# Attention block followed by a top-two mixture-of-experts block

A Trainium2 kernel in raw Bass, and a series of changes to it. Each change is traced through the code, then its result is given.

The kernel normalises 4096 tokens, projects them to queries, keys and values, runs softmax attention over 32 units of eight chunks each, and then sends each token to two of eight experts and adds the weighted results to a residual. Each engine runs its own instruction stream, and `attention` and `experts` give the tensor, scalar and vector engines the same software-pipelined step order. In attention the tensor engine computes scores two units ahead for the maxima and one set for the Exp, using rotating banks of `ps`, while bank 7 is shared by `onT_ps`, `s_ps` and `mT_ps`. The scalar engine takes the Exps and copies results out of PSUM, the vector engine reduces maxima, normalises and routes, and the sync and pool engines issue loads, stores and scatters. Explicit semaphore counts order all of them.

## The inputs

The reference program's inputs, by name, type and shape:

~~~text
L0_attn_x: float32 [16, 256, 128]
L0_attn_w_q: float32 [128, 128]
L0_attn_w_k: float32 [8, 128]
L0_attn_w_v: float32 [8, 128]
L0_attn_w_out: float32 [128, 128]
L0_attn_softmax_scale: float32 [1]
L0_ffn_norm_scale: float32 [128]
L0_ffn_gate_w: float32 [128, 8]
L0_ffn_gate_b: float32 [8]
L0_ffn_mlp1_w: float32 [8, 128, 512]
L0_ffn_mlp1_b: float32 [8, 512]
L0_ffn_mlp2_w: float32 [8, 256, 128]
L0_ffn_mlp2_b: float32 [8, 128]
~~~

## The kernel

This version passes the check below. Parts that the changes do not touch are left out, as marked.

~~~python
from contextlib import ExitStack
import numpy as np
import concourse.bass as bass
from concourse import mybir
from concourse.alu_op_type import AluOpType as ALU
ACT = mybir.ActivationFunctionType
F32 = mybir.dt.float32
BF16 = mybir.dt.bfloat16
I32 = mybir.dt.int32
AX = mybir.AxisListType.X
P = 128
B, S, D = 16, 256, 128
HEADS = 16
DK = D // HEADS
TOKENS = B * S
TILES = TOKENS // P
GROUPS = TILES // 4
E, INNER, TOPK = 8, 256, 2
LIMIT, ALPHA, EPS = 7.0, 1.702, 1e-5
UNITS = 2 * B
HU = HEADS // 2
UCOLS = HU * S
CH = 8
KROWS = 9 * DK
MROW = 96
SORTED = TOPK * TOKENS // P + E
PAIRS = SORTED // 2
ROW = D + 4
BIG = 3.0e38
def replicated(ap, times, at):
    dims = [list(d) for d in ap.ap]
    return bass.AP(ap.tensor, ap.offset, dims[:at] + [[0, times]] + dims[at:])
def await_ge(eng, semaphore, value, passed):
    eng.wait_ge(semaphore, value)
    if not isinstance(value, int):
        eng.sem_inc(passed, 1)
def build(nc, x, wq, w24, wout, nscale, gate_b, w1, b1, w2, b2, scale, out):
    ctx = ExitStack()
    with ctx:
        def sb(name, shape, dt=F32):
            return ctx.enter_context(nc.sbuf_tensor(name, shape, dt))
        def sem(name):
            return ctx.enter_context(nc.semaphore(name))
        q_dram = nc.dram_tensor("q_dram", [B, 3, P, S], BF16, kind="Internal").ap()
        bias_dram = nc.dram_tensor("bias_dram", [3, E * 2 * INNER + E * D], BF16, kind="Internal").ap()
        sorted_dram = nc.dram_tensor("sorted_dram", [SORTED * P, ROW], F32, kind="Internal").ap()
        y_dram = nc.dram_tensor("y_dram", [TOPK * TOKENS + SORTED * P, D], F32, kind="Internal").ap()
# ... lines 48 to 130 left out
        dest_i = sb("dest_i", [P, 4, 2], I32)
        yb = q_all[:, :].rearrange("p (a t c) -> p a t c", a=4, t=4)
        fb = qs[:, :, :].rearrange("p i c -> p (i c)").bitcast(F32).rearrange("p (a t d) -> p a t d", a=8, t=4)
        ps = ctx.enter_context(nc.psum_tensor("ps", [P, 8, 512], F32))
        ex_bank = [ps[:, 0, :], ps[:, 1, :], ps[:, 5, :]]
        mx_bank = [ps[:, 2, :], ps[:, 3, :], ps[:, 6, :]]
        BANKS = ((0, 1, 2, 0, 1, 2, 0, 1), (2, 0, 1, 2, 0, 1, 2, 1))
        pv_bank = ps[:, 4, :]
        onT_ps, s_ps = ps[:, 7, 0:S], ps[:, 7, 0:2 * D]
        mT_ps = ps[:, 7, S:S + S // 2].bitcast(BF16)[0:3 * HU, :]
        names = """x_in0 x_in1 x_in2 x_in3 wp_in w_in w2_in w1_in w24_ok pad_in ident_ok krow_in const_in stat var_ok std_ok ms_ok rms_ok xn_ok xT_ps xT_sb q_ps q_sb kv_ps kv_sb
            krow_ok kst_ps kst_sb v_ok bias_ok bias_w bias_r dve ones_in
            qpart q_w0 q_w1 qs_in0 qs_in1 qs_in2 qs_in3 km_in0 km_in1 ke_in0 ke_in1 v_in0 v_in1
            max_ps max_ok mpart mT_ps mT_sb m_in0 m_in1 exp_ps exp_ok pv_ok oT_sb oT_ps inv_ok on_ok onT_ps onT_sb
            s_ps s_ok oh_ok rank_ps rank_sb e_ok e_exp route_ok prow pool_row scat0 scat1
            xs_in0 xs_in1 xs_in2 xs_in3 xsT_ps xsT_sb h_ps g_ok l_ok th_ok gt_ok hid_ok hT_ps hT_sb y_ps y_ok dest_ok p_ok y_out0 y_out1 y_out2 y_out3
            yb_in0 yb_in1 yb_in2 yb_in3 f_ok fth_ok fy_ok silu_ok so_ok o_ok out_done pool_passed sp_passed pe_passed""".split()
        m = {n: sem(n) for n in names}
        q_w = [m["q_w0"], m["q_w1"]]
        qs_in = [m[f"qs_in{i}"] for i in range(4)]
        km_in, ke_in, v_in = ([m[f"{n}_in{i}"] for i in range(2)] for n in ("km", "ke", "v"))
        m_in = [m["m_in0"], m["m_in1"]]
        xs_in = [m[f"xs_in{i}"] for i in range(4)]
        yb_in = [m[f"yb_in{i}"] for i in range(4)]
        scat = [m["scat0"], m["scat1"]]
        y_out = [m[f"y_out{i}"] for i in range(4)]
        x_in = [m[f"x_in{i}"] for i in range(4)]
        N_WP, N_W = 4, 5
        TURN_O_AT, PROJECT_AT, TURN_M_AT, TURN_ON_AT, VALUES_AT = 1, 1, 3, 7, (6, 7)
        EVAC_S_AT, EVAC_M_AT, EVAC_ON_AT = 2, 3, 7
        NORM_AT = 2
        QT = TILES // 4
        def f_of(g):
            return fb[:, g % 4, :, :]
        def attention(eng, step):
            for u in range(-2, 4):
                step(u, u)
            with eng.Fori(1, UNITS // 4 - 1) as it:
                for r in range(4):
                    step(4 * it + r, 4 + r)
            for u in range(UNITS - 4, UNITS):
                step(u, u)
        def last_and_first(attend, expert):
            for i in range(3):
                attend(UNITS + i, UNITS + i)
                expert(i - 1, i - 1)
        def experts(eng, step):
            for q in range(2, 8):
                step(q, q)
            with eng.Fori(2, PAIRS // 4 - 1) as it:
                for r in range(4):
                    step(4 * it + r, 8 + r)
            for q in range(PAIRS - 4, PAIRS + 2):
                step(q, q)
        block = ctx.enter_context(nc.Block())
        @block.sync
        def _(sp):
            xv = x.rearrange("(t p) d -> p t d", p=P)
            for h in range(4):
                sp.dma_start(x_all[:, QT * h:QT * h + QT, :], xv[:, QT * h:QT * h + QT, :]).then_inc(x_in[h], 16)
            def load_q(u, n, g, gn):
                await_ge(sp, q_w[gn % 2], 32 * (g // 2) + 32, m["sp_passed"])
                if n >= 4:
                    await_ge(sp, m["exp_ps"], CH * (u - 3), m["sp_passed"])
                src = q_dram[bass.ds(2 * g + (n % 4) // 2, 1)].rearrange("a i (d h) s -> (a i d) (h s)", d=DK)
                src = src[:, (n % 2) * UCOLS:(n % 2 + 1) * UCOLS]
                sp.dma_start(qs[0:KROWS, n % 4, :], replicated(src, 3, 0)).then_inc(qs_in[n % 4], 16)
            def load_k(dst, b, s):
                sp.dma_start(dst, k_stack[:, bass.ds(b * S, S)]).then_inc(s, 16)
            def load_v(b, n):
                sp.dma_start(v_use[:, n % 2, :, :], v_all[:, bass.ds(2 * b, 2), :]).then_inc(v_in[n % 2], 16)
            await_ge(sp, m["ones_in"], 1, m["sp_passed"])
            for u in range(3):
                load_q(u, u, 0, 0)
            await_ge(sp, m["kst_sb"], 1, m["sp_passed"])
            await_ge(sp, m["v_ok"], 1, m["sp_passed"])
            load_k(k_max[:, 0, :], 0, km_in[0])
            load_k(k_max[:, 1, :], 1, km_in[1])
            load_k(k_exp[:, 0, :], 0, ke_in[0])
            load_v(0, 0)
            def load_early(n):
                if n < 4:
# ... lines 213 to 215 left out
                    sp.dma_start(sorted_dram.rearrange("(t p) c -> p t c", p=P)[:, at:at + SORTED // 4, :],
                                 replicated(pad_row[:, :], SORTED // 4, 1)).then_inc(m["pad_in"], 16)
                else:
                    if n == 4:
                        sp.dma_start(w2_sb[:, :], w2).then_inc(m["w2_in"], 16)
# ... lines 221 to 224 left out
            def turn(u, n):
                if n >= 0:
                    loads(u, n)
                if -1 <= n <= UNITS - 2:
                    await_ge(sp, m["mT_sb"], u + 2, m["sp_passed"])
                    sp.dma_start(qs[MROW:MROW + 3, (n + 1) % 4, :], m_T[:, (n + 1) % 2, :]
                                 ).then_inc(m_in[(n + 1) % 2], 16)
            def loads(u, n):
                if n + 3 < UNITS:
                    load_q(u + 3, n + 3, (u - n % 4) // 4 + (n % 4 + 3) // 4, n // 4 + (n % 4 + 3) // 4)
                if n % 2 == 0 and n // 2 + 2 < B:
                    await_ge(sp, m["max_ps"], CH * (u + 2), m["sp_passed"])
                    if n < 4:
                        sp.wait_ge(m["kst_sb"], 4)
                    load_k(k_max[:, (n // 2) % 2, :], (u - n % 2) // 2 + 2, km_in[(n // 2) % 2])
                if n % 2 == 0 and n // 2 + 1 < B:
                    if n >= 2:
                        await_ge(sp, m["exp_ps"], CH * u, m["sp_passed"])
                    load_k(k_exp[:, (n // 2 + 1) % 2, :], (u - n % 2) // 2 + 1, ke_in[(n // 2 + 1) % 2])
                if n % 2 == 1 and n // 2 + 1 < B:
                    if n >= 3:
                        await_ge(sp, m["pv_ok"], u - 1, m["sp_passed"])
                    else:
                        sp.wait_ge(m["v_ok"], 2)
# ... lines 249 to 263 left out
            with sp.Fori(1, 3) as it:
                for r in range(8):
                    turn(8 * it + r, 8 + r)
            for u in range(24, UNITS):
                turn(u, u)
            await_ge(sp, scat[0], 8 * TOPK * TILES, m["sp_passed"])
            await_ge(sp, scat[1], 8 * TOPK * TILES, m["sp_passed"])
            def load_sorted(q, n):
                if n >= 4:
                    await_ge(sp, m["xsT_ps"], q - 3, m["sp_passed"])
                    await_ge(sp, m["p_ok"], q - 3, m["sp_passed"])
                    await_ge(sp, m["dest_ok"], 3 * (q - 3), m["sp_passed"])
                sp.dma_start(xs[:, n % 4, :, :],
                             sorted_dram[bass.ds(q * 2 * P, 2 * P), :].rearrange("(t p) c -> p t c", p=P)
                             ).then_inc(xs_in[n % 4], 16)
            for q in range(4):
                load_sorted(q, q)
            with sp.Fori(1, PAIRS // 4) as it:
                for r in range(4):
                    load_sorted(4 * it + r, 4 + r)
            for r in range(4):
                await_ge(sp, y_out[r], 4 * SORTED, m["sp_passed"])
            yv = y_dram[0:TOPK * TOKENS, :].rearrange("(t p k) d -> p t (k d)", p=P, k=TOPK)
            ov = out.rearrange("(t p) d -> p t d", p=P)
            for g in range(4):
                sp.dma_start(yb[:, g, :, :], yv[:, 4 * g:4 * g + 4, :]).then_inc(yb_in[g], 16)
            for g in range(GROUPS):
                await_ge(sp, m["o_ok"], g + 1, m["sp_passed"])
                sp.dma_start(ov[:, 4 * g:4 * g + 4, :], x_all[:, 4 * g:4 * g + 4, :]).then_inc(m["out_done"], 16)
                if g + 4 < GROUPS:
                    sp.dma_start(yb[:, g, :, :], yv[:, 4 * g + 16:4 * g + 20, :]).then_inc(yb_in[g], 16)
            await_ge(sp, m["out_done"], 16 * GROUPS, m["sp_passed"])
        @block.gpsimd
        def _(pool):
            gp = nc.gpsimd
            count = [0]
            def link(ins):
                count[0] += 1
                ins.then_inc(m["prow"], 1)
                await_ge(pool, m["prow"], count[0], m["pool_passed"])
            link(gp.memset(ones_f[:, :], 1.0))
            link(gp.affine_select(out=ident[:, :], in_=ones_f[:, :], compare_op=ALU.is_equal, fill=0.0, base=0,
                                  pattern=[[-1, P]], channel_multiplier=1))
# ... lines 307 to 349 left out
            PER = 6
            def scatter(t, n):
                r = n % 2
                done = PER * t
                if n >= 2:
                    await_ge(pool, scat[r], 32 * ((t - r) // 2), m["pool_passed"])
                gp.tensor_copy(r_col[:, r, :], lnb[:, 1, bass.ds(t, 1)]).then_inc(m["pool_row"], 1)
                gp.tensor_tensor(t_raw[:, r, :], xn_all[:, bass.ds(t, 1), :].rearrange("p a d -> p (a d)"),
                                 ns_row[:, :], ALU.mult).then_inc(m["pool_row"], 1)
                gp.tensor_copy(pos_st[:, r, :], pos_i[:, bass.ds(t, 1), :].rearrange("p a k -> p (a k)")
                               ).then_inc(m["pool_row"], 1)
# ... lines 361 to 376 left out
            await_ge(pool, m["pad_in"], 64, m["pool_passed"])
            await_ge(pool, m["w_in"], 16 * N_W, m["pool_passed"])
            for t in range(4):
                scatter(t, t)
# ... lines 381 to 400 left out
            def send(q, n):
                r = n % 4
                await_ge(pool, m["y_ok"], 2 * q + 2, m["pool_passed"])
                for t in range(2):
                    gp.indirect_dma_start(out=y_dram, out_offset=bass.IndirectOffsetOnAxis(ap=dest_i[:, r, t:t + 1], axis=0),
                                          in_=ys[:, r, t, :], in_offset=None).then_inc(y_out[r], 16)
# ... lines 407 to 415 left out
            for q in range(PAIRS - 2, PAIRS):
                send(q, q)
            for g in range(GROUPS):
                await_ge(pool, m["so_ok"], g + 1, m["pool_passed"])
                gp.tensor_tensor(x_all[:, 4 * g:4 * g + 4, :], x_all[:, 4 * g:4 * g + 4, :], f_of(g), ALU.add
                                 ).then_inc(m["o_ok"], 1)
        @block.scalar
        def _(act):
            sc = nc.scalar
            projections = (
                (ns_col[:, :], nscale.rearrange("(d a) -> d a", a=1)),
                (w24_sb[:, :], w24), (wq_sb[:, :], wq),
                (sc_col[:, :], scale.rearrange("(a d) -> a d", a=1).to_broadcast([P, 1])),
            )
            others = (
                (bias_in[:, 0:32], b1.rearrange("(p c) -> p c", p=P)),
                (bias_in[:, 32:40], b2.rearrange("(p c) -> p c", p=P)),
                (ns_row[:, :], nscale.rearrange("(a d) -> a d", a=1).to_broadcast([P, D])),
                (gb_row[:, :], gate_b.rearrange("(a d) -> a d", a=1).to_broadcast([P, E])),
                (wout_sb[:, :], wout),
            )
            for dst, src in projections:
                act.dma_start(dst, src).then_inc(m["wp_in"], 16)
            for dst, src in others:
                act.dma_start(dst, src).then_inc(m["w_in"], 16)
            def deviation(h):
                act.wait_ge(m["var_ok"], h + 1)
                sc.activation(lnb[:, 3, QT * h:QT * h + QT], lnb[:, 2, QT * h:QT * h + QT], ACT.Sqrt
                              ).then_inc(m["std_ok"], 1)
            def evac_xT(g):
                act.wait_ge(m["xT_ps"], g + 1)
                if g >= 2:
                    act.wait_ge(m["kv_ps"], g - 1)
                sc.activation(xnT[:, g % 2, :], ps[:, g % 2, :], ACT.Copy).then_inc(m["xT_sb"], 1)
            def evac_q(g):
                act.wait_ge(m["q_ps"], g + 1)
                sc.activation(q_all[:, g * 512:(g + 1) * 512], ps[:, 2 + g % 2, :], ACT.Identity,
                              scale=sc_col[:, 0:1]).then_inc(m["q_sb"], 1)
            def evac_kv(g):
                act.wait_ge(m["kv_ps"], g + 1)
                sc.activation(kvg[:, 4 * g:4 * g + 4, :], ps[:, 4 + g % 2, 0:96].rearrange("p (t c) -> p t c", t=4),
                              ACT.Copy).then_inc(m["kv_sb"], 1)
            def evac_kst(i):
                act.wait_ge(m["kst_ps"], i + 1)
                sc.activation(k_stack[:, i * 1024:(i + 1) * 1024], ps[:, 6 + i % 2, :].bitcast(BF16),
                              ACT.Copy).then_inc(m["kst_sb"], 1)
            deviation(0)
            deviation(1)
            act.wait_ge(m["wp_in"], 16 * N_WP)
            for g in range(GROUPS + 1):
                if g < GROUPS:
                    evac_xT(g)
                if g >= 1:
                    evac_q(g - 1)
                    evac_kv(g - 1)
                if g in (1, 2):
                    deviation(g + 1)
                if g == 6:
                    evac_kst(0)
                    evac_kst(1)
            evac_kst(2)
            evac_kst(3)
            act.wait_ge(m["ms_ok"], 1)
            sc.activation(lnb[:, 5, :], lnb[:, 4, :], ACT.Sqrt).then_inc(m["rms_ok"], 1)
            act.wait_ge(m["e_ok"], 1)
            sc.activation(rs[:, 5, :], rs[:, 4, :], ACT.Exp).then_inc(m["e_exp"], 1)
            def step(u, n):
                if 0 <= n < UNITS:
                    between(u, n)
                    for k in range(CH):
                        act.wait_ge(m["exp_ps"], CH * u + k + 1)
                        if k == 0 and n >= 2:
                            act.wait_ge(m["pv_ok"], u - 1)
                        sc.activation(probs[:, n % 2, k, :], ex_bank[BANKS[n % 2][k]], ACT.Exp).then_inc(m["exp_ok"], 1)
                        if k == EVAC_S_AT:
                            evac_s(u, n)
                        if k == EVAC_M_AT and n <= UNITS - 2:
                            evac_m(u, n)
                        if k == EVAC_ON_AT:
                            evac_on(u, n)
                else:
                    evac_s(u, n)
                    between(u, n)
                    if -1 <= n <= UNITS - 2:
                        evac_m(u, n)
                    evac_on(u, n)
            def between(u, n):
                if 0 <= n - 2 < UNITS:
                    act.wait_ge(m["pv_ok"], u - 1)
                    if n - 2 >= 2:
                        act.wait_ge(m["oT_ps"], u - 3)
                    sc.activation(o_T[:, n % 2, :], pv_bank, ACT.Copy).then_inc(m["oT_sb"], 1)
            def evac_m(u, n):
                act.wait_ge(m["mT_ps"], u + 2)
                if n + 1 >= 2:
                    act.wait_ge(m_in[(n + 1) % 2], 16 * ((u + 1 - (n + 1) % 2) // 2))
                sc.activation(m_T[:, (n + 1) % 2, :], mT_ps, ACT.Copy
                              ).then_inc(m["mT_sb"], 1)
            def evac_on(u, n):
                if n % 2 == 1 and 0 <= n - 3 < UNITS:
                    act.wait_ge(m["onT_ps"], (u - 1) // 2)
                    sc.activation(o_nT[:, :], onT_ps, ACT.Copy).then_inc(m["onT_sb"], 1)
            def evac_s(u, n):
                if n % 2 == 0 and 0 <= n - 4 < UNITS:
                    act.wait_ge(m["s_ps"], (u - 2) // 2)
                    if n == 4:
                        act.wait_ge(m["route_ok"], 1)
                    sc.activation(s_all[:, bass.ds(u - 4, 2), :], s_ps.rearrange("p (t d) -> p t d", t=2),
                                  ACT.Copy, scale=0.5).then_inc(m["s_ok"], 1)
            attention(act, step)
            def expert(q, n):
                if 0 <= n - 2 < PAIRS:
                    act.wait_ge(m["hT_ps"], q - 1)
                    if n - 2 >= 1:
                        act.wait_ge(m["y_ps"], q - 2)
                    sc.activation(hT, ps[:, 5, :], ACT.Copy, scale=0.5).then_inc(m["hT_sb"], 1)
                if 0 <= n + 1 < PAIRS:
                    act.wait_ge(m["xsT_ps"], q + 2)
                    if n == -1:
                        act.wait_ge(m["pv_ok"], UNITS - 1)
                    if n + 1 >= 2:
                        act.wait_ge(m["h_ps"], q)
                    sc.activation(xT[:, (n + 1) % 2, :], ps[:, 6, 0:256], ACT.Copy).then_inc(m["xsT_sb"], 1)
                if 0 <= n < PAIRS:
                    act.wait_ge(m["g_ok"], q + 1)
                    if n >= 2:
                        act.wait_ge(m["gt_ok"], q - 1)
                    sc.activation(th[:, n % 2, :], glu[:, n % 2, :], ACT.Tanh, scale=ALPHA / 2).then_inc(m["th_ok"], 1)
                if 0 <= n - 2 < PAIRS:
                    act.wait_ge(m["y_ps"], q - 1)
                    act.wait_ge(m["p_ok"], q - 1)
                    if n - 2 >= 4:
                        act.wait_ge(y_out[(n - 2) % 4], 32 * ((q - 2 - (n - 2) % 4) // 4))
                    for t in range(2):
                        sc.activation(ys[:, (n - 2) % 4, t, :], ps[:, 4, t * D:(t + 1) * D], ACT.Identity,
                                      scale=p_st[:, (n - 2) % 4, t:t + 1]).then_inc(m["y_ok"], 1)
            last_and_first(step, expert)
            experts(act, expert)
            for g in range(GROUPS):
                act.wait_ge(m["f_ok"], g + 1)
                sc.activation(fb[:, 4 + g % 4, :, :], f_of(g), ACT.Tanh, scale=0.5).then_inc(m["fth_ok"], 1)
        @block.tensor
        def _(pe):
# ... lines 559 to 561 left out
            pe.wait_ge(m["wp_in"], 16 * N_WP)
            def turn_keys(i):
                pe.wait_ge(m["krow_ok"], i // 2 + 1)
                if i >= 2:
                    pe.wait_ge(m["kst_sb"], i - 1)
                for t in range(8):
                    last = te.transpose(ps[:, 6 + i % 2, :].bitcast(BF16)[:, t * P:(t + 1) * P],
                                        k_rows[:, 8 * i + t, :], ident_b[:, :])
                last.then_inc(m["kst_ps"], 1)
# ... lines 571 to 594 left out
            pe.wait_ge(m["const_in"], 2)
            pe.wait_ge(m["w_in"], 16 * N_W)
            pe.wait_ge(m["kv_sb"], GROUPS)
            pe.wait_ge(m["kst_sb"], 4)
            pe.wait_ge(m["q_sb"], GROUPS)
            pe.wait_ge(m["xT_sb"], GROUPS)
            def chunks_since(n, k):
                return 1 + (BANKS[1 - n % 2] + BANKS[n % 2][:k])[::-1].index(BANKS[n % 2][k])
            def scores_exp(u, n, k):
                tt, j = k // 4, k % 4
                if k == 0:
                    pe.wait_ge(m_in[n % 2], 16 * ((u - n % 2) // 2) + 16)
                    pe.wait_ge(ke_in[(n // 2) % 2], 16 * ((u - n % 4) // 4) + 16)
                bank, since = BANKS[n % 2][k], chunks_since(n, k)
                if n > 0 or k >= since:
                    pe.wait_ge(m["exp_ok"], CH * u + k - since + 1)
                te.matmul(ex_bank[bank], k_exp[:, (n // 2) % 2, tt * P:(tt + 1) * P],
                          qs[:, n % 4, j * 512:(j + 1) * 512], start=True, stop=True).then_inc(m["exp_ps"], 1)
            def scores_max(u, n, k):
                st, j = k // 4, k % 4
                if k == 0:
                    pe.wait_ge(qs_in[n % 4], 16 * ((u - n % 4) // 4) + 16)
                    pe.wait_ge(km_in[(n // 2) % 2], 16 * ((u - n % 4) // 4) + 16)
                bank, since = BANKS[n % 2][k], chunks_since(n, k)
                if n > 0 or k >= since:
                    pe.wait_ge(m["max_ok"], CH * u + k - since + 1)
                for e in range(2):
                    at = (2 * j + e) * S + st * P
                    last = te.matmul(mx_bank[bank][:, e * S:(e + 1) * S], qs[0:MROW, n % 4, at:at + P],
                                     k_max[0:MROW, (n // 2) % 2, :], start=True, stop=True)
                last.then_inc(m["max_ps"], 1)
            def values(v, n, tt):
                if tt == 0:
                    pe.wait_ge(m["exp_ok"], CH * v + CH)
                    pe.wait_ge(v_in[(n // 2) % 2], 16 * ((v - n % 4) // 4) + 16)
                    if n >= 1:
                        pe.wait_ge(m["on_ok"], 2 * v)
                    if n == 0:
                        pe.wait_ge(m["rank_sb"], 1)
                for j in range(4):
                    last = te.matmul(pv_bank[32 * j:32 * j + 32, :], v_use[:, (n // 2) % 2, tt, :],
                                     probs[:, n % 2, 4 * tt + j, :], start=(tt == 0), stop=(tt == 1))
                if tt == 1:
                    last.then_inc(m["pv_ok"], 1)
            def turn_m(u, n):
                if not -1 <= n <= UNITS - 2:
                    return
                pe.wait_ge(m["mpart"], 5 * (u + 2))
                if n % 2 == 0 and n >= 4:
                    pe.wait_ge(m["s_ok"], (u - 2) // 2)
                elif n >= 0:
                    pe.wait_ge(m["mT_sb"], u + 1)
                for st in range(2):
                    last = te.transpose(mT_ps[:, st * P:(st + 1) * P],
                                        m_parts[:, (n + 1) % 2, st, :, :].rearrange("p i h -> p (i h)"), ident_b[:, :])
                last.then_inc(m["mT_ps"], 1)
            def ranks():
                pe.wait_ge(m["oh_ok"], 1)
                te.matmul(pv_bank[:, 0:256], before[:, :], oh_b[:, :], start=True, stop=True)
                te.matmul(pv_bank[:, 256:512], ones_b[:, :], oh_b[:, :], start=True, stop=True
                          ).then_inc(m["rank_ps"], 1)
            def turn_o(u, n):
                if 0 <= n - 2 < UNITS:
                    pe.wait_ge(m["oT_sb"], u - 1)
                    for i in range(4):
                        last = te.transpose(pv_bank[:, i * P:(i + 1) * P], o_T[:, n % 2, i * P:(i + 1) * P], ident[:, :])
                    last.then_inc(m["oT_ps"], 1)
            def turn_on(u, n):
                if n % 2 == 1 and 0 <= n - 3 < UNITS:
                    pe.wait_ge(m["on_ok"], 2 * (u - 1))
                    pe.wait_ge(m["mT_sb"], (u + 2) if n <= UNITS - 2 else UNITS)
                    for st in range(2):
                        last = te.transpose(onT_ps[:, st * P:(st + 1) * P], o_n[:, st, :], ident[:, :])
                    last.then_inc(m["onT_ps"], 1)
            def project(u, n):
                if n % 2 == 0 and 0 <= n - 4 < UNITS:
                    pe.wait_ge(m["onT_sb"], (u - 2) // 2)
                    for st in range(2):
                        last = te.matmul(s_ps[:, st * D:(st + 1) * D], o_nT[:, st * P:(st + 1) * P], wout_sb[:, :],
                                         start=True, stop=True)
                    last.then_inc(m["s_ps"], 1)
            def step(u, n):
                for k in range(CH):
                    if 0 <= n < UNITS:
                        scores_exp(u, n, k)
                    if n + 2 < UNITS:
                        scores_max(u + 2, n + 2, k)
                    if k == PROJECT_AT:
                        project(u, n)
                    if k == TURN_O_AT:
                        turn_o(u, n)
                    if k == 2 and n == 1:
                        ranks()
                    if k == TURN_M_AT:
                        turn_m(u, n)
                    if k == TURN_ON_AT:
                        turn_on(u, n)
                    if k in VALUES_AT and 0 <= n - 1 < UNITS:
                        values(u - 1, n - 1, VALUES_AT.index(k))
            attention(pe, step)
            packed = [None, None]
            def expert(q, n):
                if n == -1:
                    pe.wait_ge(m["max_ok"], CH * UNITS)
                if n == 0:
                    pe.wait_ge(m["exp_ok"], CH * UNITS)
                    pe.wait_ge(m["bias_r"], 16)
                    pe.wait_ge(m["w1_in"], 64)
                    pe.wait_ge(m["w2_in"], 16)
                if n == 2:
                    pe.wait_ge(m["on_ok"], 2 * UNITS)
                if n >= 0 and n % 4 == 0:
                    for h in range(2):
                        if h == 1 or n < PAIRS:
                            packed[h] = pe.value_load(eid_i[0:1, h, bass.ds((q - n % 4) // 4, 1)],
                                                      min_val=0, max_val=8 ** 8 - 1)
                if 0 <= n - 2 < PAIRS:
                    r = n % 2
                    pe.wait_ge(m["hid_ok"], q - 1)
                    if n - 2 >= 1:
                        pe.wait_ge(m["hT_sb"], q - 2)
                    for i in range(4):
                        last = te.transpose(ps[:, 5, i * P:(i + 1) * P], hid[:, r, i * P:(i + 1) * P], ident[:, :])
                    last.then_inc(m["hT_ps"], 1)
                if 0 <= n + 1 < PAIRS:
                    pe.wait_ge(xs_in[(n + 1) % 4], 16 * ((q + 1 - (n + 1) % 4) // 4) + 16)
                    if n + 1 >= 1:
                        pe.wait_ge(m["xsT_sb"], q + 1)
                    for t in range(2):
                        last = te.transpose(ps[:, 6, t * P:(t + 1) * P], xs[:, (n + 1) % 4, t, 0:D], ident[:, :])
                    last.then_inc(m["xsT_ps"], 1)
                if 0 <= n < PAIRS:
                    if n >= 2:
                        pe.wait_ge(m["l_ok"], q - 1)
                    await_ge(pe, m["xsT_sb"], q + 1, m["pe_passed"])
                    for t in range(2):
                        e = pe.snap((packed[0] >> (3 * (2 * (n % 4) + t))) & (E - 1))
                        bank = ps[:, 2 * (n % 2) + t, :]
                        te.matmul(bank, ones_b[0:3, :], bias_rows[:, bass.ds(e * 2 * INNER, 2 * INNER)], start=True, stop=False)
                        last = te.matmul(bank, xT[:, n % 2, t * P:(t + 1) * P], w1_sb[:, bass.ds(e * 2 * INNER, 2 * INNER)],
                                         start=False, stop=True)
                    last.then_inc(m["h_ps"], 1)
                if 0 <= n - 2 < PAIRS:
                    if n - 2 >= 1:
                        pe.wait_ge(m["y_ok"], 2 * (q - 2))
                    await_ge(pe, m["hT_sb"], q - 1, m["pe_passed"])
                    for t in range(2):
                        e = pe.snap((packed[1] >> (3 * (2 * (n % 4) + t))) & (E - 1))
                        yt = ps[:, 4, t * D:(t + 1) * D]
                        te.matmul(yt, ones_b[0:3, :], bias_rows[:, bass.ds(e * D + E * 2 * INNER, D)], start=True, stop=False)
                        for c in range(2):
                            last = te.matmul(yt, hT[:, (2 * t + c) * P:(2 * t + c + 1) * P],
                                             w2_sb[:, bass.ds(e * 2 * D + c * D, D)], start=False, stop=(c == 1))
                    last.then_inc(m["y_ps"], 1)
# ... lines 749 to 751 left out
        def _(dve):
            ve = nc.vector
            count = [0]
            def link(ins):
                count[0] += 1
                ins.then_inc(m["dve"], 1)
                dve.wait_ge(m["dve"], count[0])
            def statistics(h):
                dve.wait_ge(x_in[h], 16)
                for t in range(QT * h, QT * h + QT):
                    last = ve.bn_stats(st6[:, t, :], x_all[:, t, :])
                last.then_inc(m["stat"], 1)
                dve.wait_ge(m["stat"], 2 * h + 1)
                for t in range(QT * h, QT * h + QT):
                    last = ve.bn_aggr(mv[:, t, :], st6[:, t, :])
                last.then_inc(m["stat"], 1)
                dve.wait_ge(m["stat"], 2 * h + 2)
                ve.tensor_scalar(lnb[:, 2, QT * h:QT * h + QT], mv[:, QT * h:QT * h + QT, 1], EPS, None, ALU.add
                                 ).then_inc(m["var_ok"], 1)
            def norm(h):
                dve.wait_ge(m["std_ok"], h + 1)
                link(ve.reciprocal(lnb[:, 0, QT * h:QT * h + QT], lnb[:, 3, QT * h:QT * h + QT]))
                for t in range(QT * h, QT * h + QT):
                    ve.tensor_scalar(xn_all[:, t, :], x_all[:, t, :], mv[:, t, 0:1], lnb[:, 0, t:t + 1],
                                     ALU.subtract, ALU.mult).then_inc(m["xn_ok"], 1)
            def key_rows(h):
                a, b = 16 * h, 16 * h + 16
                dve.wait_ge(m["kv_sb"], 4 * h + 4)
                kf = kvg[:, a:b, E:E + DK]
                link(ve.tensor_copy(k_p[:, 0, a:b, :], kf))
                link(ve.tensor_tensor(k_rest[:, 0, a:b, :], kf, k_p[:, 0, a:b, :], ALU.subtract))
                link(ve.tensor_copy(k_p[:, 1, a:b, :], k_rest[:, 0, a:b, :]))
                link(ve.tensor_tensor(k_p[:, 2, a:b, :], k_rest[:, 0, a:b, :], k_p[:, 1, a:b, :], ALU.subtract))
                for jj in range(3):
                    at = 3 * jj * DK
                    last = ve.tensor_copy(k_rows[:, a:b, at:at + 3 * DK].rearrange("p t (i d) -> p t i d", i=3),
                                          replicated(k_p[:, jj, a:b, :], 3, 2))
                last.then_inc(m["krow_ok"], 1)
                ve.tensor_copy(v_all[:, a:b, 0:DK], kvg[:, a:b, E + DK:24]).then_inc(m["v_ok"], 1)
            statistics(0)
            statistics(1)
            norm(0)
            dve.wait_ge(m["wp_in"], 16 * N_WP)
            ve.tensor_scalar(w24_sb[:, 0:E], w24_sb[:, 0:E], ns_col[:, 0:1], None, ALU.mult).then_inc(m["w24_ok"], 1)
            norm(1)
            statistics(2)
            statistics(3)
            norm(2)
            norm(3)
            dve.wait_ge(m["krow_in"], 2)
            key_rows(0)
            key_rows(1)
            link(ve.tensor_tensor(lnb[:, 6, :], mv[:, :, 1], rstd, ALU.mult))
            link(ve.tensor_tensor(lnb[:, 7, :], lnb[:, 6, :], rstd, ALU.mult))
            ve.tensor_scalar(lnb[:, 4, :], lnb[:, 7, :], EPS, None, ALU.add).then_inc(m["ms_ok"], 1)
            dve.wait_ge(m["w_in"], 16 * N_W)
            link(ve.tensor_copy(bias_parts[:, 0, :], bias_in[:, :]))
            link(ve.tensor_tensor(bias_rest[:, 0, :], bias_in[:, :], bias_parts[:, 0, :], ALU.subtract))
            link(ve.tensor_copy(bias_parts[:, 1, :], bias_rest[:, 0, :]))
            ve.tensor_tensor(bias_parts[:, 2, :], bias_rest[:, 0, :], bias_parts[:, 1, :], ALU.subtract).then_inc(m["bias_ok"], 1)
            def t3(i):
                return rt[:, i, :].rearrange("p (t e) -> p t e", e=E)
            def over_e(col):
                return replicated(col, E, 2)
            def over_t(row):
                return replicated(row, TILES, 1)
            dve.wait_ge(m["const_in"], 2)
            def best_two():
                dve.wait_ge(m["rms_ok"], 1)
                link(ve.reciprocal(rms, lnb[:, 5, :]))
                yield
# ... lines 823 to 839 left out
                yield
                ve.tensor_tensor(rs[:, 4, :], rs[:, 2, :], rs[:, 0, :], ALU.subtract).then_inc(m["e_ok"], 1)
                link(ve.tensor_tensor(t3(6), t3(5), over_e(rs[:, 2, :]), ALU.is_equal))
                yield
# ... lines 844 to 849 left out
                ve.tensor_tensor(oh_b[:, :], rt[:, 4, :], rt[:, 8, :], ALU.add).then_inc(m["oh_ok"], 1)
                dve.wait_ge(m["e_exp"], 1)
                link(ve.tensor_scalar(rs[:, 6, :], rs[:, 5, :], 1.0, None, ALU.add))
                yield
# ... lines 854 to 915 left out
            def route(n, k):
                if n < 1:
                    next(routing[0], None)
                elif n > 1 or k >= 4:
                    next(routing[1], None)
# ... lines 921 to 961 left out
            def step(u, n):
                if n + 2 < UNITS:
                    for k in range(CH):
                        st, j = k // 4, k % 4
                        dve.wait_ge(m["max_ps"], CH * (u + 2) + k + 1)
                        ve.tensor_reduce(maxes[:, n % 2, st, 2 * j:2 * j + 2],
                                         mx_bank[BANKS[n % 2][k]].rearrange("p (e t) -> p e t", e=2), AX, ALU.max
                                         ).then_inc(m["max_ok"], 1)
                        if n < 4:
                            route(n, k)
                        if k < 2 and n > -2:
                            split_m(u + 1, n + 1, k + 1)
                        if k in (NORM_AT, NORM_AT + 1):
                            normalise(u, n, k - NORM_AT)
                    split_m(u + 2, n + 2, 0)
                    if n == 3:
                        for _ in routing[1]:
                            pass
                else:
                    if n == UNITS - 2:
                        split_m(u + 1, n + 1, 1)
                        split_m(u + 1, n + 1, 2)
                    normalise(u, n, 0)
                    normalise(u, n, 1)
            attention(dve, step)
            def expert(q, n):
                if not 0 <= n < PAIRS:
                    return
                r = n % 2
                hb = ps[:, 2 * r:2 * r + 2, :]
                g3 = glu[:, r, :].rearrange("p (t c) -> p t c", t=2)
                l3 = lin[:, r, :].rearrange("p (t c) -> p t c", t=2)
                dve.wait_ge(m["h_ps"], q + 1)
                if n == 0:
                    dve.wait_ge(m["pv_ok"], UNITS)
                if n >= 2:
                    dve.wait_ge(m["gt_ok"], q - 1)
                    dve.wait_ge(m["hid_ok"], q - 1)
                ve.tensor_scalar(g3, hb[:, :, 0:INNER], LIMIT, None, ALU.min).then_inc(m["g_ok"], 1)
                ve.tensor_scalar(l3, hb[:, :, INNER:], LIMIT, -LIMIT, ALU.min, ALU.max).then_inc(m["l_ok"], 1)
                dve.wait_ge(m["g_ok"], q + 1)
                dve.wait_ge(m["th_ok"], q + 1)
                ve.scalar_tensor_tensor(gt[:, r, :], th[:, r, :], 1.0, glu[:, r, :], ALU.add, ALU.mult).then_inc(m["gt_ok"], 1)
                dve.wait_ge(m["gt_ok"], q + 1)
                dve.wait_ge(m["l_ok"], q + 1)
                if n >= 2:
                    dve.wait_ge(m["hT_ps"], q - 1)
                ve.scalar_tensor_tensor(hid[:, r, :], lin[:, r, :], 1.0, gt[:, r, :], ALU.add, ALU.mult).then_inc(m["hid_ok"], 1)
            last_and_first(step, expert)
            experts(dve, expert)
            dve.wait_ge(m["s_ok"], B)
            def add_up(g, choice):
                f = f_of(g)
                if choice == 0:
                    dve.wait_ge(yb_in[g % 4], 16 * (g // 4) + 16)
                    if g >= 4:
                        dve.wait_ge(m["o_ok"], g - 3)
                    ve.tensor_tensor(f, xn_all[:, 4 * g:4 * g + 4, :], yb[:, g % 4, :, 0:D], ALU.add).then_inc(m["fy_ok"], 1)
                else:
                    dve.wait_ge(m["fy_ok"], g + 1)
                    ve.tensor_tensor(f, f, yb[:, g % 4, :, D:2 * D], ALU.add).then_inc(m["f_ok"], 1)
            add_up(0, 0)
            add_up(0, 1)
            for g in range(GROUPS):
                f = f_of(g)
                if g + 1 < GROUPS:
                    add_up(g + 1, 0)
                dve.wait_ge(m["f_ok"], g + 1)
                dve.wait_ge(m["fth_ok"], g + 1)
                ve.scalar_tensor_tensor(f, fb[:, 4 + g % 4, :, :], 1.0, f, ALU.add, ALU.mult).then_inc(m["silu_ok"], 1)
# ... lines 1032 to 1035 left out
def kernel(L0_attn_x, L0_attn_w_q, L0_attn_w_k, L0_attn_w_v, L0_attn_w_out, L0_attn_softmax_scale,
# ... lines 1037 to 1060 left out
    args = [nc.dram_tensor(k, v.shape, mybir.dt.from_np(v.dtype), kind="ExternalInput").ap() for k, v in arrays.items()]
    out = nc.dram_tensor("out_0", (TOKENS, D), F32, kind="ExternalOutput").ap()
# ... lines 1063 to 1066 left out
~~~

## The check

Each version is built for the chip and then run in the instruction-level simulator with its race detector on. The run must end, and the outputs must be finite and agree with the reference within bounds. A version can fail by a data race (a PSUM bank conflict among them), a semaphore race, a deadlock, NaN or inf, wrong values, a read of memory that it has not written, or a refusal by the build. The simulator fills memory that was never written with NaN and refuses most reads of bytes that still belong to an earlier tile.

## Change 1, to the kernel above

~~~diff
--- before.py
+++ after.py
@@ -156,9 +156,7 @@
         y_out = [m[f"y_out{i}"] for i in range(4)]
         x_in = [m[f"x_in{i}"] for i in range(4)]
         N_WP, N_W = 4, 5
-        TURN_O_AT, PROJECT_AT, TURN_M_AT, TURN_ON_AT, VALUES_AT = 1, 1, 3, 7, (6, 7)
-        EVAC_S_AT, EVAC_M_AT, EVAC_ON_AT = 2, 3, 7
-        NORM_AT = 2
+        NORM_AT = 3
         QT = TILES // 4
         def f_of(g):
             return fb[:, g % 4, :, :]
@@ -487,11 +485,11 @@
                         if k == 0 and n >= 2:
                             act.wait_ge(m["pv_ok"], u - 1)
                         sc.activation(probs[:, n % 2, k, :], ex_bank[BANKS[n % 2][k]], ACT.Exp).then_inc(m["exp_ok"], 1)
-                        if k == EVAC_S_AT:
+                        if k == 2:
                             evac_s(u, n)
-                        if k == EVAC_M_AT and n <= UNITS - 2:
+                        if k == 4 and n <= UNITS - 2:
                             evac_m(u, n)
-                        if k == EVAC_ON_AT:
+                        if k == 7:
                             evac_on(u, n)
                 else:
                     evac_s(u, n)
@@ -640,9 +638,7 @@
                 if not -1 <= n <= UNITS - 2:
                     return
                 pe.wait_ge(m["mpart"], 5 * (u + 2))
-                if n % 2 == 0 and n >= 4:
-                    pe.wait_ge(m["s_ok"], (u - 2) // 2)
-                elif n >= 0:
+                if n >= 0:
                     pe.wait_ge(m["mT_sb"], u + 1)
                 for st in range(2):
                     last = te.transpose(mT_ps[:, st * P:(st + 1) * P],
@@ -662,7 +658,8 @@
             def turn_on(u, n):
                 if n % 2 == 1 and 0 <= n - 3 < UNITS:
                     pe.wait_ge(m["on_ok"], 2 * (u - 1))
-                    pe.wait_ge(m["mT_sb"], (u + 2) if n <= UNITS - 2 else UNITS)
+                    if n >= 5:
+                        pe.wait_ge(m["s_ok"], (u - 3) // 2)
                     for st in range(2):
                         last = te.transpose(onT_ps[:, st * P:(st + 1) * P], o_n[:, st, :], ident[:, :])
                     last.then_inc(m["onT_ps"], 1)
@@ -679,18 +676,18 @@
                         scores_exp(u, n, k)
                     if n + 2 < UNITS:
                         scores_max(u + 2, n + 2, k)
-                    if k == PROJECT_AT:
+                    if k == 0:
                         project(u, n)
-                    if k == TURN_O_AT:
+                    if k == 2:
                         turn_o(u, n)
-                    if k == 2 and n == 1:
-                        ranks()
-                    if k == TURN_M_AT:
+                        if n == 1:
+                            ranks()
+                    if k == 4:
                         turn_m(u, n)
-                    if k == TURN_ON_AT:
+                    if k == 5:
                         turn_on(u, n)
-                    if k in VALUES_AT and 0 <= n - 1 < UNITS:
-                        values(u - 1, n - 1, VALUES_AT.index(k))
+                    if k >= 6 and 0 <= n - 1 < UNITS:
+                        values(u - 1, n - 1, k - 6)
             attention(pe, step)
             packed = [None, None]
             def expert(q, n):
~~~

The change moves project, turn_o, turn_m, turn_on, evac_m and normalise to other chunk positions and gives turn_m and turn_on different waits on s_ok and mT_sb. Two things are to be checked: whether turn_m writes mT_ps only while evac_s is not reading bank 7 of ps, and whether turn_on writes onT_ps only while evac_m is not reading that bank.

At even n from 4, `project` in chunk 0 writes `s_ps`, and `evac_s` reads it on the scalar engine after the Exp of chunk 2. `turn_m` in chunk 4 waits for `mpart` and for `mT_sb` u + 1, posted one step earlier. The `scores_exp` of chunk 4 has since = 3, so it waits for `exp_ok` 8u + 2, the Exps of chunks 0 and 1. None of these counts `evac_s`, so this place is open from step 4 on.

At n = 3, `turn_m` posts `mT_ps` in chunk 4, and `evac_m` reads it after the Exp of chunk 4. `turn_on` in chunk 5 waits for `on_ok` 4; its `s_ok` wait stands under `if n >= 5:`. The `scores_exp` before it waits for 24 + 5 - 3 + 1 = 27, the Exps of chunks 0 to 2.

So `turn_on` can write `onT_ps` while `evac_m` reads `mT_ps`. The columns differ, but the Trainium skill's page "PSUM — Partial Sum Buffer" forbids two engines in one bank and quadrant at once. Step 3 precedes step 4, so this conflict is met first.

Verdict: it fails with a data race.

Result: the version failed with a data race.

~~~text
PsumBankConflict: PSUM bank conflict (core 0): PE WRITE(ps) and the earlier Activation READ(ps) both use PSUM bank 7, partitions 0-31, and nothing orders them: the earlier instruction is Activation instruction #79 and engine PE is only synchronized with Activation instructions through #76. Two engines may not access one 2048-byte PSUM bank within the same 32-partition quadrant at the same time, reads included and whether or not their bytes overlap (here partitions 0-23 on Activation and 0-127 on PE): the bank is one single-ported RAM per partition and the hardware does not arbitrate. On trn2 the NEFF runs to completion and NRT reports TRAINIUM_NC_ERROR_TYPE_PSUM_COLLISION (NRT_EXEC_COMPLETED_WITH_ERR, code 1004), a colliding read can return corrupted data and a colliding Activation or DVE write is mostly dropped; measured for every pairing of a PE write, an Activation read or write and a DVE read or write in one block, clean across quadrants and across banks. Order the two with a semaphore wait, or put them on different banks. (neuron-cc's scheduler fences such pairs, in a pass concourse does not run; Tile serializes the accesses to each PSUM bank.)
[cut]
~~~

## Change 2, to the kernel above

~~~diff
--- before.py
+++ after.py
@@ -473,12 +473,12 @@
                 if g == 6:
                     evac_kst(0)
                     evac_kst(1)
-            evac_kst(2)
-            evac_kst(3)
-            act.wait_ge(m["ms_ok"], 1)
-            sc.activation(lnb[:, 5, :], lnb[:, 4, :], ACT.Sqrt).then_inc(m["rms_ok"], 1)
-            act.wait_ge(m["e_ok"], 1)
-            sc.activation(rs[:, 5, :], rs[:, 4, :], ACT.Exp).then_inc(m["e_exp"], 1)
+            def evac_roots():
+                act.wait_ge(m["ms_ok"], 1)
+                sc.activation(lnb[:, 5, :], lnb[:, 4, :], ACT.Sqrt).then_inc(m["rms_ok"], 1)
+            def choice_exp():
+                act.wait_ge(m["e_ok"], 1)
+                sc.activation(rs[:, 5, :], rs[:, 4, :], ACT.Exp).then_inc(m["e_exp"], 1)
             def step(u, n):
                 if 0 <= n < UNITS:
                     between(u, n)
@@ -494,10 +494,16 @@
                         if k == EVAC_ON_AT:
                             evac_on(u, n)
                 else:
+                    if n == -2:
+                        evac_kst(2)
+                        evac_kst(3)
+                        evac_roots()
                     evac_s(u, n)
                     between(u, n)
                     if -1 <= n <= UNITS - 2:
                         evac_m(u, n)
+                    if n == -1:
+                        choice_exp()
                     evac_on(u, n)
             def between(u, n):
                 if 0 <= n - 2 < UNITS:
@@ -630,6 +636,7 @@
                     if n >= 1:
                         pe.wait_ge(m["on_ok"], 2 * v)
                     if n == 0:
+                        pe.wait_ge(m["kst_sb"], 4)
                         pe.wait_ge(m["rank_sb"], 1)
                 for j in range(4):
                     last = te.matmul(pv_bank[32 * j:32 * j + 32, :], v_use[:, (n // 2) % 2, tt, :],
@@ -679,6 +686,9 @@
                         scores_exp(u, n, k)
                     if n + 2 < UNITS:
                         scores_max(u + 2, n + 2, k)
+                    if n == -2 and k == 4:
+                        turn_keys(2)
+                        turn_keys(3)
                     if k == PROJECT_AT:
                         project(u, n)
                     if k == TURN_O_AT:
@@ -789,8 +799,8 @@
                 last.then_inc(m["krow_ok"], 1)
                 ve.tensor_copy(v_all[:, a:b, 0:DK], kvg[:, a:b, E + DK:24]).then_inc(m["v_ok"], 1)
             statistics(0)
+            norm(0)
             statistics(1)
-            norm(0)
             dve.wait_ge(m["wp_in"], 16 * N_WP)
             ve.tensor_scalar(w24_sb[:, 0:E], w24_sb[:, 0:E], ns_col[:, 0:1], None, ALU.mult).then_inc(m["w24_ok"], 1)
             norm(1)
~~~

The change moves the last evac_kst calls, the Sqrt and the routing Exp into step, adds turn_keys calls at n == -2, and runs norm(0) before statistics(1). Two things are to be checked: whether choice_exp, placed after evac_m, posts e_exp without a circular wait, and whether the ps banks that turn_keys(2) and turn_keys(3) write hold nothing still to be read.

`choice_exp` stands at n == -1 behind `evac_m`, which needs `mT_ps` 1 and so `mpart` 5. The vector engine's wait for `e_exp` stands in `best_two` behind three printed `yield` lines, and `route` makes at most one `next` per chunk, after that chunk's `tensor_reduce`. The wait therefore cannot come before the reduce of chunk 3 at n == -2. It holds back nothing in the place below, which lies earlier.

`turn_keys(i)` writes `ps[:, 6 + i % 2, :]`, so `turn_keys(2)` writes bank 6, which is also `mx_bank[2]`. At n == -2 `scores_max` serves unit 0 with `BANKS[0]`: chunk 2 goes to index 2, bank 6, and posts `max_ps` 3. The vector engine reduces that bank after this count and then posts `max_ok` 3.

In chunk 4 `scores_max` uses index 1 with since = 3 and waits only for `max_ok` 2. `turn_keys(2)` follows and waits for `krow_ok` 2 and `kst_sb` 1, neither of which counts the reduce. Its eight transposes overwrite bank 6 with nothing ordering them against the read of chunk 2's scores.

Verdict: it fails with a data race.

Result: the version failed with a data race.

~~~text
PsumBankConflict: PSUM bank conflict (core 0): DVE READ(ps) and the earlier PE WRITE(ps) both use PSUM bank 6, partitions 0-31, and nothing orders them: the earlier instruction is PE instruction #122 and engine DVE is only synchronized with PE instructions through #110. Two engines may not access one 2048-byte PSUM bank within the same 32-partition quadrant at the same time, reads included and whether or not their bytes overlap (here partitions 0-127 on PE and 0-127 on DVE): the bank is one single-ported RAM per partition and the hardware does not arbitrate. On trn2 the NEFF runs to completion and NRT reports TRAINIUM_NC_ERROR_TYPE_PSUM_COLLISION (NRT_EXEC_COMPLETED_WITH_ERR, code 1004), a colliding read can return corrupted data and a colliding Activation or DVE write is mostly dropped; measured for every pairing of a PE write, an Activation read or write and a DVE read or write in one block, clean across quadrants and across banks. Order the two with a semaphore wait, or put them on different banks. (neuron-cc's scheduler fences such pairs, in a pass concourse does not run; Tile serializes the accesses to each PSUM bank.)
[cut]
~~~

## Change 3, to the kernel above

~~~diff
--- before.py
+++ after.py
@@ -156,9 +156,7 @@
         y_out = [m[f"y_out{i}"] for i in range(4)]
         x_in = [m[f"x_in{i}"] for i in range(4)]
         N_WP, N_W = 4, 5
-        TURN_O_AT, PROJECT_AT, TURN_M_AT, TURN_ON_AT, VALUES_AT = 1, 1, 3, 7, (6, 7)
-        EVAC_S_AT, EVAC_M_AT, EVAC_ON_AT = 2, 3, 7
-        NORM_AT = 2
+        NORM_AT = 3
         QT = TILES // 4
         def f_of(g):
             return fb[:, g % 4, :, :]
@@ -487,11 +485,11 @@
                         if k == 0 and n >= 2:
                             act.wait_ge(m["pv_ok"], u - 1)
                         sc.activation(probs[:, n % 2, k, :], ex_bank[BANKS[n % 2][k]], ACT.Exp).then_inc(m["exp_ok"], 1)
-                        if k == EVAC_S_AT:
+                        if k == 2:
                             evac_s(u, n)
-                        if k == EVAC_M_AT and n <= UNITS - 2:
+                        if k == 3 and n <= UNITS - 2:
                             evac_m(u, n)
-                        if k == EVAC_ON_AT:
+                        if k == 7:
                             evac_on(u, n)
                 else:
                     evac_s(u, n)
@@ -662,7 +660,8 @@
             def turn_on(u, n):
                 if n % 2 == 1 and 0 <= n - 3 < UNITS:
                     pe.wait_ge(m["on_ok"], 2 * (u - 1))
-                    pe.wait_ge(m["mT_sb"], (u + 2) if n <= UNITS - 2 else UNITS)
+                    if n >= 5:
+                        pe.wait_ge(m["s_ok"], (u - 3) // 2)
                     for st in range(2):
                         last = te.transpose(onT_ps[:, st * P:(st + 1) * P], o_n[:, st, :], ident[:, :])
                     last.then_inc(m["onT_ps"], 1)
@@ -679,18 +678,18 @@
                         scores_exp(u, n, k)
                     if n + 2 < UNITS:
                         scores_max(u + 2, n + 2, k)
-                    if k == PROJECT_AT:
+                    if k == 1:
                         project(u, n)
-                    if k == TURN_O_AT:
+                    if k == 2:
                         turn_o(u, n)
-                    if k == 2 and n == 1:
-                        ranks()
-                    if k == TURN_M_AT:
+                        if n == 1:
+                            ranks()
+                    if k == 4:
                         turn_m(u, n)
-                    if k == TURN_ON_AT:
+                    if k == 7:
                         turn_on(u, n)
-                    if k in VALUES_AT and 0 <= n - 1 < UNITS:
-                        values(u - 1, n - 1, VALUES_AT.index(k))
+                    if k >= 6 and 0 <= n - 1 < UNITS:
+                        values(u - 1, n - 1, k - 6)
             attention(pe, step)
             packed = [None, None]
             def expert(q, n):
~~~

The change moves turn_o, turn_m and normalise one chunk later and makes turn_on wait for s_ok instead of mT_sb. Two things are to be checked: whether evac_m has finished reading bank 7 of ps when turn_on writes onT_ps there, and whether the later turn_o, turn_m and normalise leave the waits on oT_ps, on_ok and mT_ps free of a cycle.

`evac_m` stands after the Exp of chunk 3, `turn_on` after `scores_exp` of chunk 7. At odd n chunk 7 uses bank index 1, last used in chunk 5, so since = 2 and the wait is `exp_ok` 8u + 6, the Exps of chunks 0 to 5. The Trainium skill's page "PSUM — Partial Sum Buffer" calls ScalarE's queue strict FIFO, so that step's `evac_m` is over. The last one, at n = 30, lies behind the count awaited at n = 31, which serves n = 33 too. `s_ok` (u - 3) // 2 is `evac_s` of step u - 1. Bank 7 is free.

`turn_o` in chunk 2 waits for `oT_sb`, posted by `between` at the head of the scalar step. `normalise` follows the reduces of chunks 3 and 4, whose scores precede the `on_ok` waits in chunks 6 and 7. `turn_m` in chunk 4 needs `evac_s`, fed by chunk 2's scores and `project` in chunk 1. Chunk 4's `scores_exp` waits only for `exp_ok` 8u + 2, ahead of `evac_m`. Each of these waits points to earlier tensor-engine work, so no circle closes.

Verdict: it passes the check.

Result: the version passed the check.

## Change 4, on top of change 3

~~~diff
--- before.py
+++ after.py
@@ -487,7 +487,7 @@
                         sc.activation(probs[:, n % 2, k, :], ex_bank[BANKS[n % 2][k]], ACT.Exp).then_inc(m["exp_ok"], 1)
                         if k == 2:
                             evac_s(u, n)
-                        if k == 3 and n <= UNITS - 2:
+                        if k == 4 and n <= UNITS - 2:
                             evac_m(u, n)
                         if k == 7:
                             evac_on(u, n)
@@ -638,9 +638,7 @@
                 if not -1 <= n <= UNITS - 2:
                     return
                 pe.wait_ge(m["mpart"], 5 * (u + 2))
-                if n % 2 == 0 and n >= 4:
-                    pe.wait_ge(m["s_ok"], (u - 2) // 2)
-                elif n >= 0:
+                if n >= 0:
                     pe.wait_ge(m["mT_sb"], u + 1)
                 for st in range(2):
                     last = te.transpose(mT_ps[:, st * P:(st + 1) * P],
@@ -678,7 +676,7 @@
                         scores_exp(u, n, k)
                     if n + 2 < UNITS:
                         scores_max(u + 2, n + 2, k)
-                    if k == 1:
+                    if k == 0:
                         project(u, n)
                     if k == 2:
                         turn_o(u, n)
~~~

The change moves evac_m one chunk later and project one chunk earlier, and makes turn_m wait for mpart and mT_sb, without s_ok. Two things are to be checked: whether evac_m has finished reading bank 7 of ps when turn_on writes onT_ps there, and whether evac_s has finished reading that bank when turn_m writes mT_ps.

`turn_on` runs in chunk 7 of odd n, behind that chunk's `scores_exp`. Bank index 1 was last used in chunk 5, so since = 2 and the wait is `exp_ok` 8u + 6, the Exps of chunks 0 to 5. `evac_m` now stands after the Exp of chunk 4 and ahead of that of chunk 5 in the scalar engine's FIFO queue. It has finished reading bank 7 when the count arrives, so this place holds.

At n = 4, `project` in chunk 0 writes `s_ps` and posts `s_ps` 1. `evac_s` reads bank 7 on the scalar engine after the Exp of chunk 2, which posts `exp_ok` 35. `turn_m` in chunk 4 waits for `mpart` 30 and `mT_sb` 5; the latter is `evac_m` of step 3.

The `scores_exp` of chunk 4 has since = 3 and waits for 32 + 4 - 3 + 1 = 34, the Exps of chunks 0 and 1. `evac_s` lies two scalar instructions past that point. `turn_m` can therefore write `mT_ps`, partitions 0 to 23 of bank 7, while `evac_s` still reads the same bank and quadrant.

Verdict: it fails with a data race.

Result: the version failed with a data race.

~~~text
PsumBankConflict: PSUM bank conflict (core 0): PE WRITE(ps) and the earlier Activation READ(ps) both use PSUM bank 7, partitions 0-31, and nothing orders them: the earlier instruction is Activation instruction #88 and engine PE is only synchronized with Activation instructions through #86. Two engines may not access one 2048-byte PSUM bank within the same 32-partition quadrant at the same time, reads included and whether or not their bytes overlap (here partitions 0-127 on Activation and 0-23 on PE): the bank is one single-ported RAM per partition and the hardware does not arbitrate. On trn2 the NEFF runs to completion and NRT reports TRAINIUM_NC_ERROR_TYPE_PSUM_COLLISION (NRT_EXEC_COMPLETED_WITH_ERR, code 1004), a colliding read can return corrupted data and a colliding Activation or DVE write is mostly dropped; measured for every pairing of a PE write, an Activation read or write and a DVE read or write in one block, clean across quadrants and across banks. Order the two with a semaphore wait, or put them on different banks. (neuron-cc's scheduler fences such pairs, in a pass concourse does not run; Tile serializes the accesses to each PSUM bank.)
[cut]
~~~

## Change 5, on top of change 3

~~~diff
--- before.py
+++ after.py
@@ -660,8 +660,7 @@
             def turn_on(u, n):
                 if n % 2 == 1 and 0 <= n - 3 < UNITS:
                     pe.wait_ge(m["on_ok"], 2 * (u - 1))
-                    if n >= 5:
-                        pe.wait_ge(m["s_ok"], (u - 3) // 2)
+                    pe.wait_ge(m["mT_sb"], (u + 2) if n <= UNITS - 2 else UNITS)
                     for st in range(2):
                         last = te.transpose(onT_ps[:, st * P:(st + 1) * P], o_n[:, st, :], ident[:, :])
                     last.then_inc(m["onT_ps"], 1)
@@ -686,7 +685,7 @@
                             ranks()
                     if k == 4:
                         turn_m(u, n)
-                    if k == 7:
+                    if k == 5:
                         turn_on(u, n)
                     if k >= 6 and 0 <= n - 1 < UNITS:
                         values(u - 1, n - 1, k - 6)
~~~

The change moves turn_on from chunk 7 to chunk 5 and makes it wait for mT_sb instead of s_ok. Two things are to be checked: whether the mT_sb and on_ok counts that turn_on awaits can be reached without later tensor-engine work, and whether evac_s has finished with s_ps whenever turn_on overwrites it through onT_ps.

`turn_on` in chunk 5 waits for `on_ok` 2 * (u - 1) and, through n = 30, for `mT_sb` u + 2. `evac_m` of step u posts the latter after the Exp of chunk 3 and after `mT_ps` u + 2. The scores of chunk 3 and `turn_m` in chunk 4 are both issued before chunk 5. `normalise` runs in the vector engine's chunks 3 and 4, behind `scores_max` of chunk 4, which is issued too. For n = 31 and 33 the count is `UNITS`, 32, posted by `evac_m` at n = 30. Neither count needs later tensor-engine work.

`project` fills `s_ps` at even n, `evac_s` of that step reads it, and `turn_on` overwrites it at the next odd n. In the scalar engine's FIFO queue `evac_s` of step u - 1 precedes `evac_m` of step u, so `mT_sb` u + 2 covers it. At n = 31 the count 32 covers `evac_s` of step 30, at chunk 2 ahead of `evac_m` at chunk 3. At n = 33, `turn_o` in chunk 2 waits for `oT_sb` 32, posted by `between(33, 33)` after `evac_s` of step 32. The read is always over.

Verdict: it passes the check.

Result: the version passed the check.

## Change 6, to the kernel above

~~~diff
--- before.py
+++ after.py
@@ -188,6 +188,14 @@
             xv = x.rearrange("(t p) d -> p t d", p=P)
             for h in range(4):
                 sp.dma_start(x_all[:, QT * h:QT * h + QT, :], xv[:, QT * h:QT * h + QT, :]).then_inc(x_in[h], 16)
+            for dst, src in (
+                (bias_in[:, 0:32], b1.rearrange("(p c) -> p c", p=P)),
+                (bias_in[:, 32:40], b2.rearrange("(p c) -> p c", p=P)),
+                (ns_row[:, :], nscale.rearrange("(a d) -> a d", a=1).to_broadcast([P, D])),
+                (gb_row[:, :], gate_b.rearrange("(a d) -> a d", a=1).to_broadcast([P, E])),
+                (wout_sb[:, :], wout),
+            ):
+                sp.dma_start(dst, src).then_inc(m["w_in"], 16)
             def load_q(u, n, g, gn):
                 await_ge(sp, q_w[gn % 2], 32 * (g // 2) + 32, m["sp_passed"])
                 if n >= 4:
@@ -288,10 +296,11 @@
             for g in range(4):
                 sp.dma_start(yb[:, g, :, :], yv[:, 4 * g:4 * g + 4, :]).then_inc(yb_in[g], 16)
             for g in range(GROUPS):
-                await_ge(sp, m["o_ok"], g + 1, m["sp_passed"])
+                if g + 4 < GROUPS:
+                    sp.wait_ge(m["f_ok"], g + 1)
+                    sp.dma_start(yb[:, g, :, :], yv[:, 4 * g + 16:4 * g + 20, :]).then_inc(yb_in[g], 16)
+                sp.wait_ge(m["o_ok"], g + 1)
                 sp.dma_start(ov[:, 4 * g:4 * g + 4, :], x_all[:, 4 * g:4 * g + 4, :]).then_inc(m["out_done"], 16)
-                if g + 4 < GROUPS:
-                    sp.dma_start(yb[:, g, :, :], yv[:, 4 * g + 16:4 * g + 20, :]).then_inc(yb_in[g], 16)
             await_ge(sp, m["out_done"], 16 * GROUPS, m["sp_passed"])
         @block.gpsimd
         def _(pool):
@@ -427,17 +436,8 @@
                 (w24_sb[:, :], w24), (wq_sb[:, :], wq),
                 (sc_col[:, :], scale.rearrange("(a d) -> a d", a=1).to_broadcast([P, 1])),
             )
-            others = (
-                (bias_in[:, 0:32], b1.rearrange("(p c) -> p c", p=P)),
-                (bias_in[:, 32:40], b2.rearrange("(p c) -> p c", p=P)),
-                (ns_row[:, :], nscale.rearrange("(a d) -> a d", a=1).to_broadcast([P, D])),
-                (gb_row[:, :], gate_b.rearrange("(a d) -> a d", a=1).to_broadcast([P, E])),
-                (wout_sb[:, :], wout),
-            )
             for dst, src in projections:
                 act.dma_start(dst, src).then_inc(m["wp_in"], 16)
-            for dst, src in others:
-                act.dma_start(dst, src).then_inc(m["w_in"], 16)
             def deviation(h):
                 act.wait_ge(m["var_ok"], h + 1)
                 sc.activation(lnb[:, 3, QT * h:QT * h + QT], lnb[:, 2, QT * h:QT * h + QT], ACT.Sqrt
~~~

The change issues the five w_in loads from the sync engine instead of the scalar engine, and refills yb after f_ok, ahead of the output store that waits for o_ok. Two things are to be checked: whether every reader of the moved loads' buffers waits for the full w_in count, and whether f_ok covers both reads of a yb slot before its refill.

Five loads each add 16 to `w_in`, 80 in all, and `N_W` is 5. The vector engine waits for `16 * N_W` before it copies `bias_in` and before its routing steps. The pool engine waits for it before the `scatter` that reads `ns_row`, and the tensor engine before the attention whose `project` reads `wout_sb`. The Trainium skill's page "DMA: Bandwidth & Descriptors" says that only a DMA's full 16 means its data has landed; 80 requires all five. The sync engine issues the loads before its first wait, so nothing holds them back.

`GROUPS` is 8, so g = 0 to 3 refill slot g. `add_up(g, 0)` reads columns `0:D` of the slot and posts `fy_ok`; `add_up(g, 1)` waits for `fy_ok` g + 1, reads `D:2 * D` and posts `f_ok`. The count g + 1 thus stands behind both reads. `add_up(g + 4, 0)` waits for `yb_in[g % 4]` 32, the refill itself. The store still waits for `o_ok` g + 1, and the refill ahead of it needs no `o_ok` beyond g, so every wait is reached.

Verdict: it passes the check.

Result: the version passed the check.
